# # Cross-step software pipelining of the FFN up-projection, attention output moved to other PSUM banks, and reordering on four of the five engines

A Trainium2 kernel in raw Bass, reviewed for correctness before it was run.

## The reference

~~~python
import numpy as np
import jax
import jax.numpy as jnp
def _softmax(x, axis=-1):
    return jax.nn.softmax(x, axis=axis)
def _gelu(x):
    return jax.nn.gelu(x, approximate=True)
def _silu(x):
    return jax.nn.silu(x)
def _sigmoid(x):
    return jax.nn.sigmoid(x)
def _layernorm(x, axis=-1, eps=1e-05):
    m = jnp.mean(x, axis=axis, keepdims=True)
    v = jnp.var(x, axis=axis, keepdims=True)
    return (x - m) / jnp.sqrt(v + eps)
def _scatter_add(tgt, idx, src, axis=0):
    return tgt.at[idx].add(src)
def _segment_sum(src, seg, n):
    return jax.ops.segment_sum(src, seg, n)
kernel_name = 'mk_prb_d1_jaxref_r4_2f3741'
def setup_inputs(seed: int=0):
    np.random.seed(seed)
    _w = jnp.asarray
    def _L0_attn_setup():
        import jax, jax.numpy as jnp
        import numpy as np
        B, N, C, H = (8, 1024, 256, 16)
        D = C // H
        EPS = 1e-12
        def _l2norm(x):
            n = jnp.sqrt(jnp.sum(x * x, axis=-1, keepdims=True))
            return x / jnp.maximum(n, EPS)
        key = jax.random.key(seed)
        ks = jax.random.split(key, 5)
        return {'x': jax.random.normal(ks[0], (B, N, C), dtype=jnp.float32), 'qkv_w': jax.random.normal(ks[1], (C, 3 * C), dtype=jnp.float32) * 0.02, 'qkv_b': jax.random.normal(ks[2], (3 * C,), dtype=jnp.float32) * 0.02, 'proj_w': jax.random.normal(ks[3], (C, C), dtype=jnp.float32) * 0.02, 'proj_b': jax.random.normal(ks[4], (C,), dtype=jnp.float32) * 0.02}
    _L0_attn_in = _L0_attn_setup()
    def _L0_ffn_setup():
        import jax, jax.numpy as jnp
        import numpy as np
        HIDDEN = 256
        INTER = 1024
        key = jax.random.key(seed)
        k1, k2, k3, k4, k5 = jax.random.split(key, 5)
        hidden_states = jax.random.normal(k1, (4, 512, HIDDEN), dtype=jnp.float32)
        W1 = jax.random.normal(k2, (HIDDEN, INTER), dtype=jnp.float32) * (1.0 / np.sqrt(HIDDEN))
        b1 = jax.random.normal(k3, (INTER,), dtype=jnp.float32) * 0.02
        W2 = jax.random.normal(k4, (INTER, HIDDEN), dtype=jnp.float32) * (1.0 / np.sqrt(INTER))
        b2 = jax.random.normal(k5, (HIDDEN,), dtype=jnp.float32) * 0.02
        return {'hidden_states': hidden_states, 'W1': W1, 'b1': b1, 'W2': W2, 'b2': b2}
    _L0_ffn_in = _L0_ffn_setup()
    _d = {'L0_attn_x': _L0_attn_in['x'], 'L0_attn_qkv_w': _L0_attn_in['qkv_w'], 'L0_attn_qkv_b': _L0_attn_in['qkv_b'], 'L0_attn_proj_w': _L0_attn_in['proj_w'], 'L0_attn_proj_b': _L0_attn_in['proj_b'], 'L0_ffn_W1': _L0_ffn_in['W1'], 'L0_ffn_b1': _L0_ffn_in['b1'], 'L0_ffn_W2': _L0_ffn_in['W2'], 'L0_ffn_b2': _L0_ffn_in['b2']}
    _x0 = _d['L0_attn_x']
    _d['L0_attn_x'] = jax.random.normal(jax.random.fold_in(jax.random.key(seed), 1), (8, 1024, 256), dtype=_x0.dtype)
    del _x0
    return _d
def reference(L0_attn_x, L0_attn_qkv_w, L0_attn_qkv_b, L0_attn_proj_w, L0_attn_proj_b, L0_ffn_W1, L0_ffn_b1, L0_ffn_W2, L0_ffn_b2):
    def _L0_attn_ref(x, qkv_w, qkv_b, proj_w, proj_b):
        import jax, jax.numpy as jnp
        import numpy as np
        B, N, C, H = (8, 1024, 256, 16)
        D = C // H
        EPS = 1e-12
        def _l2norm(x):
            n = jnp.sqrt(jnp.sum(x * x, axis=-1, keepdims=True))
            return x / jnp.maximum(n, EPS)
        b, n, c = x.shape
        qkv = (x @ qkv_w + qkv_b).reshape(b, n, 3, H, D)
        qkv = jnp.transpose(qkv, (2, 0, 3, 1, 4))
        q, k, v = (qkv[0], qkv[1], qkv[2])
        q = _l2norm(q)
        k = _l2norm(k)
        kv = jnp.einsum('bhnd,bhne->bhde', k, v)
        out = jnp.einsum('bhnd,bhde->bhne', q, kv)
        out = jnp.transpose(out, (0, 2, 1, 3)).reshape(b, n, c)
        return out @ proj_w + proj_b
    def _L0_ffn_ref(hidden_states, W1, b1, W2, b2):
        import jax, jax.numpy as jnp
        import numpy as np
        HIDDEN = 256
        INTER = 1024
        h = jax.nn.relu(jnp.einsum('bsh,hi->bsi', hidden_states, W1) + b1)
        return jnp.einsum('bsi,ih->bsh', h, W2) + b2
    x = L0_attn_x
    xn = _layernorm(x, axis=-1)
    x = x + _L0_attn_ref(xn, L0_attn_qkv_w, L0_attn_qkv_b, L0_attn_proj_w, L0_attn_proj_b) + _L0_ffn_ref(xn, L0_ffn_W1, L0_ffn_b1, L0_ffn_W2, L0_ffn_b2)
    return x
_drawn_inputs = setup_inputs
def setup_inputs(seed=0):
    import zlib
    import numpy as np
    out = dict(_drawn_inputs(seed))
    spreads = {}
    factors = {'L0_attn_proj_b': 6.418, 'L0_ffn_b1': 8.0, 'L0_ffn_b2': 6.418}
    for name, (base, spread) in spreads.items():
        noise = np.random.default_rng([zlib.crc32(name.encode()), seed]).standard_normal(out[name].shape)
        drawn = base * np.exp(spread * noise) if base else spread * noise
        out[name] = jnp.asarray(drawn.astype(out[name].dtype))
    for name, factor in factors.items():
        out[name] = (out[name] * factor).astype(out[name].dtype)
    return out
~~~

## The kernel before

This version passed the check below.

Parts that the change does not touch are left out, as marked.

~~~python
from contextlib import ExitStack
import numpy as np
import concourse.bass as bass
import concourse.mybir as mybir
F32, F32R = mybir.dt.float32, mybir.dt.float32r
ACT = mybir.ActivationFunctionType
ALU = mybir.AluOpType
AXIS = mybir.AxisListType
P = 128
BATCHES, TOKENS, C = 8, 1024, 256
HEADS = 16
D = C // HEADS
INTER = 1024
HALF = TOKENS // 2
TILES = HALF // P
PAIR = 2
PAIRS = TILES // PAIR
KC = C // P
JC = INTER // P
LN_EPS = 1e-5
NORM_EPS = 1e-12
RING = 4
PARTS = JC // 2
AHEAD = 2
BLOCK = 32
GROUPS = P // BLOCK
MOVES = GROUPS * GROUPS
def build(nc, x, qkv_w, qkv_b, proj_w, proj_b, w1, b1, w2, b2, out):
# ... lines 29 to 31 left out
    with ctx:
        def sb(name, shape, dtype=F32):
            return ctx.enter_context(nc.sbuf_tensor(name, shape, dtype))
        def bank(name):
            return ctx.enter_context(nc.psum_tensor(name, [P, 512], F32))
        def sem(name):
            return ctx.enter_context(nc.semaphore(name))
        w1_hi, w1_lo = (sb(f"w1_{n}", [P, KC, INTER], F32R) for n in ("hi", "lo"))
        w2_hi, w2_lo = (sb(f"w2_{n}", [P, JC, C], F32R) for n in ("hi", "lo"))
        wqk_hi, wqk_lo = (sb(f"wqk_{n}", [P, KC, 2 * C], F32R) for n in ("hi", "lo"))
        wv_hi, wv_lo = (sb(f"wv_{n}", [P, KC, C], F32R) for n in ("hi", "lo"))
# ... lines 43 to 45 left out
        bias_v = sb("bias_v", [P, KC])
        bias_h = sb("bias_h", [P, JC])
        ident = sb("ident", [P, P])
        ones = sb("ones", [P, P], F32R)
# ... lines 50 to 76 left out
        unread = sb("unread", [P, 1])
        w2_raw = sb("w2_raw", [P, JC, C])
        wvp_raw = sb("wvp_raw", [P, 2, KC, C])
        bias_ffn, ones_f32 = k_sum, bv_ks[:, 0, :]
        wqk_raw = qk[:, 0:KC, :]
        w1_raw = y_sb[:].rearrange("p u t c -> p (u t c)").rearrange("p (k n) -> p k n", k=KC)
        wv_raw, proj_raw = wvp_raw[:, 0], wvp_raw[:, 1]
        w_bank = [bank(f"w_bank{k}") for k in range(2)]
        v_bank = [bank(f"v_bank{k}") for k in range(2)]
        o_bank = [bank(f"o_bank{k}") for k in range(2)]
        g_bank = bank("g_bank")
        kv_bank = bank("kv_bank")
        ks_all = g_bank[:, 0:C]
        first_banks = [o_bank, [g_bank, kv_bank]]
        kv_raw = kv_bank[:].rearrange("p (g w n) -> p g w n", g=KC, w=2)
        x_loaded = [sem(f"x_loaded{u}") for u in range(2)]
# ... lines 93 to 109 left out
        xT_hi_done, xT_lo_done = sem("xT_hi_done"), sem("xT_lo_done")
        qk_ready, qk_biased, qk_sq_done, qk_ss_done = (sem(f"qk_{n}") for n in ("ready", "biased", "sq_done", "ss_done"))
        qk_v_done, qk_sd_done, qk_y0_done, qk_e1_done, qk_e2_done, qk_rn_done = (
            sem(f"qk_{n}_done") for n in ("v", "sd", "y0", "e1", "e2", "rn"))
        k_done, q_done = sem("k_done"), sem("q_done")
        k_hi_done, k_lo_done, k_sum_step = (sem(n) for n in ("k_hi_done", "k_lo_done", "k_sum_step"))
        ks_hi_done, ks_done = sem("ks_hi_done"), sem("ks_done")
# ... lines 117 to 120 left out
        y_ready = sem("y_ready")
        y_done = sem("y_done")
        g_hi_done, g_lo_done, kv_ready, bv_ks_done = (sem(n) for n in ("g_hi_done", "g_lo_done", "kv_ready", "bv_ks_done"))
        kv_biased, kv_sum_done, kv_masked, kv_hi_done, kv_done = (
            sem(n) for n in ("kv_biased", "kv_sum_done", "kv_masked", "kv_hi_done", "kv_done"))
        m_ready, m_hi_done, m_lo_done = sem("m_ready"), sem("m_hi_done"), sem("m_lo_done")
        o_ready, o_done = sem("o_ready"), sem("o_done")
        def wait(eng, semaphore, count):
            if not (isinstance(count, int) and count <= 0):
                eng.wait_ge(semaphore, count)
        def by_tile(columns):
# ... lines 132 to 134 left out
        def all_batches(eng, body, written_out=1):
            body(0, False)
            with eng.Fori(1, BATCHES - written_out) as b:
                body(b, False)
            for b in range(BATCHES - written_out, BATCHES):
                body(b, b == BATCHES - 1)
        block = ctx.enter_context(nc.Block())
        @block.sync
        def _(sp):
# ... lines 144 to 161 left out
            def load_y(b, u):
                if isinstance(b, int) and b == 0:
                    sp.wait_ge(w1_ready, PARTS)
                wait(sp, stored[u], 16 * b)
# ... lines 166 to 176 left out
            load_x(3, 1)
            def body(b, last):
                for u in range(2):
                    s = 2 * b + u
                    wait(sp, q_transposed, s + 1)
                    move(q_blocks, qT_lo[:, u].bitcast(F32), q_moved)
                    if u == 0:
                        load_y(b, 0)
                        load_y(b, 1)
                    if not last:
                        if not isinstance(b, int) or b < BATCHES - 2:
                            load_x(s + 4, u)
                        wait(sp, x_transposed, s + 1)
                        move(x_blocks, xT_raw[:], x_moved)
                pieces = 2 if last else 1
                tiles = TILES // pieces
                for u in range(2):
                    for n in range(pieces):
                        wait(sp, o_done, 4 * b + 2 * u + 2 // pieces * (n + 1))
                        sp.dma_start(out_halves[2 * b + u][:, n * tiles * C:(n + 1) * tiles * C],
                                     y_sb[:, u, n * tiles:(n + 1) * tiles, :].rearrange("p t c -> p (t c)")
                                     ).then_inc(stored[u], 16)
            all_batches(sp, body, 2)
            for u in range(2):
                sp.wait_ge(stored[u], 16 * (BATCHES + 1))
        @block.gpsimd
        def _(pool):
# ... lines 204 to 208 left out
            def add_bias(b, u):
                wait(pool, y_loaded[u], 16 * (b + 1))
                nc.gpsimd.tensor_tensor(y_sb[:, u], y_sb[:, u],
                                        bias_out[:].unsqueeze(1).to_broadcast([P, TILES, C]),
                                        ALU.add).then_inc(y_set, 1)
            def split_k(s):
                wait(pool, k_hi_done, s + 1)
# ... lines 216 to 218 left out
            def sum_k(s, u):
                k = qk[:, :, C:2 * C]
                wait(pool, k_done, s + 1)
                if u == 0:
                    nc.gpsimd.tensor_tensor(k_sum[:], k[:, 0], k[:, 1], ALU.add).then_inc(k_sum_step, 2)
                    rest = range(2, TILES)
                else:
                    rest = range(TILES)
                for t in rest:
                    wait(pool, k_sum_step, TILES * s + t)
                    nc.gpsimd.tensor_tensor(k_sum[:], k_sum[:], k[:, t], ALU.add).then_inc(k_sum_step, 1)
            def split_k_sum(b):
                wait(pool, kv_ready, b)
                wait(pool, ks_hi_done, b + 1)
                nc.gpsimd.tensor_tensor(ks_lo[:], k_sum[:], ks_hi[:].bitcast(F32),
                                        ALU.subtract).then_inc(ks_done, 1)
            def qT_low(s, u):
                wait(pool, qT_hi_done, KC * (s + 1))
                half = (slice(None), u)
# ... lines 238 to 268 left out
            pool.wait_ge(bias_o_loaded, 32)
            nc.gpsimd.tensor_tensor(bias_out[:], bias_out[:], bias_ffn[:], ALU.add).then_inc(bias_out_ready, 1)
            pool.wait_ge(bias_out_ready, 1)
            def body(b, last):
                first = isinstance(b, int) and b == 0
                for u in range(2):
                    s = 2 * b + u
                    split_k(s)
                    sum_k(s, u)
                    if u == 1:
                        split_k_sum(b)
                    if first and u == 0:
                        split_xn(1, 1)
                    qT_low(s, u)
                    add_bias(b, u)
                    if first and u == 0:
                        pool.wait_ge(wvp_loaded, 32)
                        nc.gpsimd.tensor_copy(wv_hi[:], wv_raw).then_inc(wvp_hi_ready, 1)
                        nc.gpsimd.tensor_copy(proj_hi[:], proj_raw).then_inc(wvp_hi_ready, 1)
                        pool.wait_ge(wvp_hi_ready, 2)
                        nc.gpsimd.tensor_tensor(wv_lo[:], wv_raw, wv_hi[:].bitcast(F32),
                                                ALU.subtract).then_inc(wvp_ready, 1)
                        nc.gpsimd.tensor_tensor(proj_lo[:], proj_raw, proj_hi[:].bitcast(F32),
                                                ALU.subtract).then_inc(wvp_ready, 1)
                    if not last:
                        split_xn(s + 2, u)
            all_batches(pool, body)
        @block.scalar
        def _(act):
            def copy(to, what):
                return nc.scalar.activation(to, what, ACT.Copy)
            def ln_sqrt(s):
                wait(act, ln_v_done, s + 1)
                nc.scalar.activation(ln_sd[:], ln_v[:], ACT.Sqrt).then_inc(ln_sd_done, 1)
            def xn_high(s, u):
                wait(act, xn_done, s + 1)
                wait(act, g_done, s - 1)
                copy(xn_hi[:, u], xn[:]).then_inc(xn_hi_done, 1)
            def k_sum_high(b):
# ... lines 308 to 314 left out
            def xT_high(s, u):
                wait(act, x_moved, 16 * MOVES * (s - 1))
                for k in range(KC):
                    copy(xT_hi[:, u, k, :], xT_raw[:, k, :]).then_inc(xT_hi_done, 1)
            def qk_square(s, t):
                wait(act, qk_biased, TILES * s + t + 1)
                wait(act, qk_ss_done, TILES * s + t - 1)
                nc.scalar.activation(qk_sq[:, t % 2, :], qk[:, t, :], ACT.Square).then_inc(qk_sq_done, 1)
            def qk_sqrt(s):
                wait(act, qk_v_done, s + 1)
                nc.scalar.activation(qk_sd[:], qk_v[:], ACT.Sqrt).then_inc(qk_sd_done, 1)
            def k_high(s):
                wait(act, k_done, s + 1)
                wait(act, g_done, s)
                copy(k_hi[:], qk[:, :, C:2 * C]).then_inc(k_hi_done, 1)
            def h_chunk(s, j):
                wait(act, h_ready, JC * s + j + 1)
                nc.scalar.activation(h_hi[:, j % RING, :], w_bank[j % 2][:], ACT.Relu, bias=bias_h[:, j:j + 1])
                nc.scalar.activation(w_bank[j % 2][:], w_bank[j % 2][:], ACT.Relu,
                                     bias=bias_h[:, j:j + 1]).then_inc(h_done, 1)
            def qT_high(s, u):
                wait(act, q_moved, 16 * MOVES * (s + 1))
                for k in range(KC):
# ... lines 338 to 351 left out
                copy(m_hi[:], g_bank[:].rearrange("p (k n) -> p k n", k=KC)).then_inc(m_hi_done, 1)
            act.wait_ge(const_set, 2)
            nc.scalar.activation(unread[:], ones_f32[:, 0:1], ACT.Sqrt)
            ln_sqrt(0)
            act.wait_ge(wqk_loaded, 16)
            copy(wqk_hi[:], wqk_raw).then_inc(wqk_hi_ready, 1)
            copy(ones[:], ones_f32).then_inc(ones_ready, 1)
            xT_high_first(0, 0)
            act.wait_ge(w1_loaded, 16)
            for part in range(PARTS):
                cols = (slice(None), slice(None), slice(part * 2 * P, (part + 1) * 2 * P))
                copy(w1_hi[cols], w1_raw[cols]).then_inc(w1_hi_ready, 1)
            ln_sqrt(1)
            qk_square(0, 0)
            qk_square(0, 1)
            act.wait_ge(w2_loaded, 16)
            for part in range(PARTS):
                rows = (slice(None), slice(part * 2, (part + 1) * 2))
                copy(w2_hi[rows], w2_raw[rows]).then_inc(w2_hi_ready, 1)
                if part < 2:
                    qk_square(0, part + 2)
            xn_high(0, 0)
            act.wait_ge(bias_h_loaded, 16)
            act.wait_ge(bias_v_loaded, 16)
            qk_sqrt(0)
            def body(b, last):
                first = isinstance(b, int) and b == 0
                for u in range(2):
                    s = 2 * b + u
                    h_chunk(s, 0)
                    h_chunk(s, 1)
                    if first and u == 0:
                        xT_high_first(1, 1)
                    k_high(s)
                    h_chunk(s, 2)
                    if first and u == 0:
                        xn_high(1, 1)
                    h_chunk(s, 3)
                    if u == 1:
                        k_sum_high(b)
                    h_chunk(s, 4)
                    if not last:
                        ln_sqrt(s + 2)
                    qT_high(s, u)
                    if u == 1:
                        g_high(b)
                    h_chunk(s, 5)
                    ahead = not (last and u == 1)
                    if ahead:
                        qk_square(s + 1, 0)
                    if not last:
                        xn_high(s + 2, u)
                    h_chunk(s, 6)
                    if ahead:
                        qk_square(s + 1, 1)
                    if u == 1:
                        scale_k_sum(b)
                    h_chunk(s, 7)
                    if ahead:
                        qk_square(s + 1, 2)
                        qk_square(s + 1, 3)
                    if u == 1:
                        m_high(b)
                    if ahead:
                        qk_sqrt(s + 1)
                    if not last:
                        xT_high(s + 2, u)
            all_batches(act, body)
        @block.vector
        def _(dve):
            def less(to, whole, high):
                return nc.vector.tensor_tensor(to, whole, high.bitcast(F32), ALU.subtract)
            def rsqrt(s, v, sd, y0, e, to, sd_done, y0_done, e1_done, e2_done, to_done):
                wait(dve, sd_done, s + 1)
                nc.vector.reciprocal(y0, sd).then_inc(y0_done, 1)
                wait(dve, y0_done, s + 1)
                nc.vector.tensor_tensor(e, v, y0, ALU.mult).then_inc(e1_done, 1)
                wait(dve, e1_done, s + 1)
                nc.vector.scalar_tensor_tensor(e, e, -0.5, y0, ALU.mult, ALU.mult).then_inc(e2_done, 1)
                wait(dve, e2_done, s + 1)
                nc.vector.scalar_tensor_tensor(to, e, 1.5, y0, ALU.add, ALU.mult).then_inc(to_done, 1)
                wait(dve, to_done, s + 1)
            def variance(s, b, u):
                first = isinstance(s, int) and s == 0
                if first:
                    wait(dve, x_first_loaded, 16)
                else:
                    wait(dve, x_loaded[u], 16 * (b + 1))
                for t in range(TILES):
                    if first and t == TILES // 2:
                        wait(dve, x_loaded[0], 16)
                    done = nc.vector.bn_stats(ln_parts[:, t, :], x_sb[:, u, t, :])
                done.then_inc(ln_parts_done, 1)
                wait(dve, ln_parts_done, s + 1)
                even, odd = ln_parts[:, :, 0:3], ln_parts[:, :, 3:6]
                nc.vector.tensor_tensor(ln_sum[:], even[:, :, 1], odd[:, :, 1], ALU.add)
                nc.vector.tensor_tensor(ln_dif[:], even[:, :, 1], odd[:, :, 1], ALU.subtract)
                nc.vector.tensor_tensor(ln_m2[:], even[:, :, 2], odd[:, :, 2], ALU.add).then_inc(ln_sums_done, 1)
                wait(dve, ln_sums_done, s + 1)
                nc.vector.tensor_scalar(ln_mean[:], ln_sum[:], 0.5, None, ALU.mult)
                nc.vector.tensor_scalar(ln_m2[:], ln_m2[:], 1.0 / C, LN_EPS, ALU.mult, ALU.add)
                nc.vector.scalar_tensor_tensor(ln_dif[:], ln_dif[:], 0.25, ln_dif[:], ALU.mult,
                                               ALU.mult).then_inc(ln_terms_done, 1)
                wait(dve, ln_terms_done, s + 1)
                nc.vector.tensor_tensor(ln_v[:], ln_m2[:], ln_dif[:], ALU.add).then_inc(ln_v_done, 1)
                wait(dve, ln_v_done, s + 1)
            def normalise(s, u):
                rsqrt(s, ln_v[:], ln_sd[:], ln_y0[:], ln_e[:], ln_rstd[:],
                      ln_sd_done, ln_y0_done, ln_e1_done, ln_e2_done, ln_rstd_done)
                if isinstance(s, int) and s <= 2:
                    wait(dve, xT_ready, KC * s)
                else:
                    wait(dve, x_transposed, s - 2)
                wait(dve, xn_split_done, s)
                for t in range(TILES):
                    done = nc.vector.tensor_scalar(xn[:, t, :], x_sb[:, u, t, :], ln_mean[:, t:t + 1],
                                                   ln_rstd[:, t:t + 1], ALU.subtract, ALU.mult)
                done.then_inc(xn_done, 1)
            def transpose_blocks(to, token_major, done):
                for a in range(PAIRS):
                    pair = token_major[:, a * PAIR:(a + 1) * PAIR, :].rearrange("p b (k j c) -> p b k j c", k=KC, c=BLOCK)
                    last = nc.vector.transpose(to[:, :, :, a].rearrange("p j k c b -> p b k j c"), pair)
                last.then_inc(done, 1)
            def transpose_x(s):
                wait(dve, xn_done, s + 1)
                wait(dve, x_moved, 16 * MOVES * (s - 2))
                transpose_blocks(x_blocks, xn[:], x_transposed)
            def transpose_q(s):
                wait(dve, q_done, s + 1)
                wait(dve, q_moved, 16 * MOVES * s)
                transpose_blocks(q_blocks, qk[:, :, 0:C], q_transposed)
            def xT_low_first(s, u):
                for k in range(KC):
                    wait(dve, xT_hi_done, KC * s + k + 1)
                    less(by_tile(xT_lo[:, u, k, :]), in_pairs(first_banks[u][k][:]),
                         by_tile(xT_hi[:, u, k, :])).then_inc(xT_lo_done, 1)
            def xT_low(s, u):
                for k in range(KC):
                    wait(dve, xT_hi_done, KC * s + k + 1)
                    less(xT_lo[:, u, k, :], xT_raw[:, k, :], xT_hi[:, u, k, :]).then_inc(xT_lo_done, 1)
            def add_qk_bias(s, t):
                if t == 0:
                    wait(dve, q_transposed, s)
                    wait(dve, k_lo_done, s)
                    wait(dve, k_sum_step, TILES * s)
                wait(dve, qk_ready, TILES * s + t + 1)
                nc.vector.tensor_tensor(qk[:, t, :], v_bank[t % 2][:], bias_qk[:], ALU.add).then_inc(qk_biased, 1)
            def sum_squares(s, t):
                wait(dve, qk_sq_done, TILES * s + t + 1)
                nc.vector.tensor_reduce(qk_v[:, t, :], qk_sq[:, t % 2, :].rearrange("p (h d) -> p h d", d=D),
                                        AXIS.X, ALU.add).then_inc(qk_ss_done, 1)
            def bound(s):
                wait(dve, qk_ss_done, TILES * (s + 1))
                nc.vector.tensor_scalar(qk_v[:], qk_v[:], NORM_EPS * NORM_EPS, None, ALU.max).then_inc(qk_v_done, 1)
            def norms(s):
                wait(dve, qk_v_done, s + 1)
                rsqrt(s, qk_v[:], qk_sd[:], qk_y0[:], qk_e[:], qk_rn[:],
                      qk_sd_done, qk_y0_done, qk_e1_done, qk_e2_done, qk_rn_done)
            def divide(n, done):
                part = qk[:, :, n * C:(n + 1) * C].rearrange("p t (h d) -> p t h d", d=D)
                by = qk_rn[:, :, n * HEADS:(n + 1) * HEADS].unsqueeze(3).to_broadcast([P, TILES, HEADS, D])
                nc.vector.tensor_tensor(part, part, by, ALU.mult).then_inc(done, 1)
            def h_low(s, j):
                wait(dve, h_done, JC * s + j + 1)
                less(h_lo[:, j % RING, :], w_bank[j % 2][:], h_hi[:, j % RING, :]).then_inc(h_lo_done, 1)
            def g_low(b):
                wait(dve, g_hi_done, b + 1)
                less(g_lo, g_bank[:].rearrange("p (k n) -> p k n", k=KC), g_hi).then_inc(g_lo_done, 1)
            def mask_kv(b):
                wait(dve, bv_ks_done, b + 1)
                nc.vector.tensor_tensor(kv[:], kv_raw[:, :, 0, :], bv_ks[:], ALU.add).then_inc(kv_biased, 1)
                wait(dve, kv_biased, b + 1)
                nc.vector.tensor_tensor(kv[:], kv_raw[:, :, 1, :], kv[:], ALU.add).then_inc(kv_sum_done, 1)
                wait(dve, kv_sum_done, b + 1)
                nc.vector.tensor_tensor(kv[:], kv[:], head_mask[:], ALU.mult).then_inc(kv_masked, 1)
                wait(dve, kv_masked, b + 1)
                nc.vector.tensor_copy(kv_hi[:], kv[:]).then_inc(kv_hi_done, 1)
                wait(dve, kv_hi_done, b + 1)
                less(kv_lo[:], kv[:], kv_hi[:]).then_inc(kv_done, 1)
# ... lines 531 to 533 left out
            def add_ffn(b, n):
                wait(dve, y_ready, 2 * b + n + 1)
                wait(dve, y_set, 2 * b + 1)
                tiles = y_sb[:, 0, 2 * n:2 * n + 2, :].rearrange("p t c -> p (t c)")
                nc.vector.tensor_tensor(tiles, o_bank[n][:], tiles, ALU.add).then_inc(y_done, 1)
            def add_attention(b, n):
                u, pair = n // 2, n % 2
                wait(dve, o_ready, 4 * b + n + 1)
                if u == 0:
                    wait(dve, y_done, 2 * b + n + 1)
                else:
                    wait(dve, y_set, 2 * b + 2)
                y = y_sb[:, u, 2 * pair:2 * pair + 2, :].rearrange("p t c -> p (t c)")
                nc.vector.tensor_tensor(y, (o_bank if u else w_bank)[pair][:], y, ALU.add).then_inc(o_done, 1)
            variance(0, 0, 0)
            normalise(0, 0)
            dve.wait_ge(wqk_hi_ready, 1)
            less(wqk_lo[:], wqk_raw, wqk_hi[:]).then_inc(wqk_ready, 1)
            xT_low_first(0, 0)
            variance(1, 0, 1)
            dve.wait_ge(bias_qk_loaded, 16)
            for t in range(TILES):
                add_qk_bias(0, t)
                if t:
                    sum_squares(0, t - 1)
            sum_squares(0, TILES - 1)
            bound(0)
            normalise(1, 1)
            def body(b, last):
                first = isinstance(b, int) and b == 0
                for u in range(2):
                    s = 2 * b + u
                    ahead = not (last and u == 1)
                    if first or u == 1:
                        norms(s)
                        divide(1, k_done)
                    h_low(s, 0)
                    if first and u == 0:
                        xT_low_first(1, 1)
                    elif ahead:
                        xT_low(s + 1, 1 - u)
                    h_low(s, 1)
                    divide(0, q_done)
                    h_low(s, 2)
                    transpose_q(s)
                    h_low(s, 3)
                    if ahead:
                        add_qk_bias(s + 1, 0)
                    if not last:
                        variance(s + 2, b + 1, u)
                    h_low(s, 4)
                    if ahead:
                        sum_squares(s + 1, 0)
                    if not last:
                        normalise(s + 2, u)
                    if u == 1:
                        g_low(b)
                    if not last:
                        transpose_x(s + 2)
                    h_low(s, 5)
                    if ahead:
                        add_qk_bias(s + 1, 1)
                        sum_squares(s + 1, 1)
                    h_low(s, 6)
                    if u == 1:
                        mask_kv(b)
                    if ahead:
                        add_qk_bias(s + 1, 2)
                        sum_squares(s + 1, 2)
                    h_low(s, 7)
                    if ahead:
                        add_qk_bias(s + 1, 3)
                        sum_squares(s + 1, 3)
                        bound(s + 1)
                    if u == 1:
                        m_low(b)
                        add_attention(b, 0)
                        add_attention(b, 1)
                        if not last:
                            norms(s + 1)
                            divide(1, k_done)
                        add_attention(b, 2)
                        add_attention(b, 3)
                    else:
                        add_ffn(b, 0)
                        add_ffn(b, 1)
            all_batches(dve, body)
        @block.tensor
        def _(pe):
            def product(to, left, right, first=True, last=True, shared=False):
                nc.tensor.matmul(to, left[0], right[0], start=first, stop=False, skip_group_check=shared)
                nc.tensor.matmul(to, left[0], right[1], start=False, stop=False, skip_group_check=shared)
                return nc.tensor.matmul(to, left[1], right[0], start=False, stop=last, skip_group_check=shared)
            def tile(t):
                return slice(t * P, (t + 1) * P)
            def of_tile(columns, t):
                first = t // PAIR * P * PAIR + t % PAIR
                return columns[:, first:(t // PAIR + 1) * P * PAIR:PAIR]
            def transpose_x(s, u):
                wait(pe, xn_done, s + 1)
                for k in range(KC):
                    for t in range(TILES):
                        done = nc.tensor.transpose(first_banks[u][k][:, tile(t)], xn[:, t, k * P:(k + 1) * P], ident[:])
                    done.then_inc(xT_ready, 1)
            def query_key(s, u, t):
                if t == 0:
                    wait(pe, xT_hi_done, KC * (s + 1))
                    wait(pe, xT_lo_done, KC * (s + 1))
                wait(pe, qk_biased, TILES * s + t - 1)
                for k in range(KC):
                    done = product(v_bank[t % 2][:],
                                   (of_tile(xT_hi[:, u, k, :], t), of_tile(xT_lo[:, u, k, :], t)),
                                   (wqk_hi[:, k, :], wqk_lo[:, k, :]), k == 0, k == KC - 1)
                done.then_inc(qk_ready, 1)
            def ffn_up(s, batch, u, j):
                if j < 2 and u == 0:
                    wait(pe, o_done, 4 * batch - 3 + j)
                if isinstance(s, int) and s == 0:
                    wait(pe, w1_ready, j // 2 + 1)
                wait(pe, h_lo_done, JC * s + j - 1)
                for k in range(KC):
                    done = product(w_bank[j % 2][:],
                                   (w1_hi[:, k, tile(j)], w1_lo[:, k, tile(j)]),
                                   (xT_hi[:, u, k, :], xT_lo[:, u, k, :]), k == 0, k == KC - 1)
                done.then_inc(h_ready, 1)
            def ffn_down(s, batch, u, j):
                if j == 0:
                    if u == 0:
                        wait(pe, o_done, 4 * batch)
                    else:
                        wait(pe, y_done, 2 * batch + 2)
                if isinstance(s, int) and s == 0:
                    wait(pe, w2_ready, j // 2 + 1)
                wait(pe, h_lo_done, JC * s + j + 1)
                r = j % RING
                for t in range(TILES):
                    to = o_bank[t // 2][:, (t % 2) * C:(t % 2 + 1) * C]
                    done = product(to, (of_tile(h_hi[:, r, :], t), of_tile(h_lo[:, r, :], t)),
                                   (w2_hi[:, j, :], w2_lo[:, j, :]),
                                   j == 0 and t % 2 == 0, j == JC - 1 and u == 0, shared=True)
                    if j == JC - 1 and u == 0 and t % 2:
                        done.then_inc(y_ready, 1)
            def gather(s, b, u):
                wait(pe, xn_split_done, s + 1)
                wait(pe, k_hi_done, s + 1)
                wait(pe, k_lo_done, s + 1)
                if u == 0:
                    wait(pe, m_lo_done, b)
                if isinstance(s, int) and s == 0:
                    wait(pe, xT_lo_done, 2 * KC)
                for t in range(TILES):
                    for k in range(KC):
# ... lines 686 to 690 left out
            def key_value(b):
                wait(pe, ks_done, b + 1)
                wait(pe, g_lo_done, b + 1)
                wait(pe, kv_sum_done, b)
                nc.tensor.matmul(ks_all, ones[:], ks_hi[:], start=True, stop=False)
                nc.tensor.matmul(ks_all, ones[:], ks_lo[:], start=False, stop=True)
# ... lines 697 to 701 left out
                        done = nc.tensor.matmul(kv_raw[:, g, 0, :], wv_lo[:, k, heads], g_hi[:, k, heads],
                                                start=False, stop=g == KC - 1 and k == KC - 1, skip_group_check=True)
                done.then_inc(kv_ready, 1)
            def project(b):
                wait(pe, kv_done, b + 1)
                for g in range(KC):
                    done = product(g_bank[:, g * C:(g + 1) * C], (kv_hi[:, g, :], kv_lo[:, g, :]),
                                   (proj_hi[:, g, :], proj_lo[:, g, :]))
                done.then_inc(m_ready, 1)
            def attend(b):
                wait(pe, m_lo_done, b + 1)
                wait(pe, qT_lo_done, 2 * b + 1)
                for t in range(2 * TILES):
                    second = t >= TILES
                    if t == TILES:
                        wait(pe, qT_lo_done, 2 * b + 2)
                    u = 1 if second else 0
                    bank_of = (o_bank if second else w_bank)[t % TILES // 2]
                    for g in range(KC):
                        done = product(bank_of[:, (t % 2) * C:(t % 2 + 1) * C],
                                       (of_tile(qT_hi[:, u, g, :], t % TILES), of_tile(qT_lo[:, u, g, :], t % TILES)),
                                       (m_hi[:, g, :], m_lo[:, g, :]),
                                       g == 0 and not second, g == KC - 1, shared=second)
                    if t % 2:
                        done.then_inc(o_ready, 1)
            def keep_warm(count):
                for _ in range(count):
                    nc.tensor.matmul(kv_bank[:, 0:P], ident[:], ident[:], start=True, stop=True)
            pe.wait_ge(const_set, 4)
            keep_warm(17)
            transpose_x(0, 0)
            keep_warm(7)
            pe.wait_ge(wqk_ready, 1)
            for t in range(TILES):
                query_key(0, 0, t)
            def body(b, last):
                first = isinstance(b, int) and b == 0
                for u in range(2):
                    s = 2 * b + u
                    ahead = not (last and u == 1)
                    for j in range(AHEAD):
                        ffn_up(s, b, u, j)
                    if first and u == 0:
                        transpose_x(1, 1)
                    for j in range(JC):
                        if j + AHEAD < JC:
                            ffn_up(s, b, u, j + AHEAD)
                        ffn_down(s, b, u, j)
                        if j == 1 and ahead:
                            query_key(s + 1, 1 - u, 0)
                        if j == 2:
                            gather(s, b, u)
                        if j in (3, 4, 5) and ahead:
                            query_key(s + 1, 1 - u, j - 2)
                        if j == 4 and u == 1:
                            if first:
                                pe.wait_ge(wvp_ready, 2)
                                pe.wait_ge(ones_ready, 1)
                            key_value(b)
                        if j == 6 and u == 1:
                            project(b)
                attend(b)
            all_batches(pe, body)
INPUTS = {"L0_attn_x": "x", "L0_attn_qkv_w": "qkv_w", "L0_attn_qkv_b": "qkv_b", "L0_attn_proj_w": "proj_w",
          "L0_attn_proj_b": "proj_b", "L0_ffn_W1": "w1", "L0_ffn_b1": "b1", "L0_ffn_W2": "w2", "L0_ffn_b2": "b2"}
def kernel(**inputs):
# ... lines 768 to 771 left out
    for name, short in INPUTS.items():
        arrays[short] = np.ascontiguousarray(inputs[name])
        tensors[short] = nc.dram_tensor(short, arrays[short].shape, mybir.dt.from_np(arrays[short].dtype),
                                        kind="ExternalInput").ap()
    tensors["out"] = nc.dram_tensor("out", arrays["x"].shape, F32, kind="ExternalOutput").ap()
# ... lines 777 to 779 left out
~~~

## The change

The change keeps TensorE fed across step boundaries. The first two `ffn_up` chunks of step s+1 are issued during chunks 6 and 7 of step s, and ScalarE and VectorE process those chunks early as well. To free `w_bank` for this, the first half of `attend` now accumulates in `v_bank`, and the waits on `o_done`, `y_done` and `qk_biased` move to the places where each bank is really reused. The opening step gets its own order, and `qT_high`, `qT_low`, `mask_kv` and the squares are shifted off the critical path.

~~~diff
--- before.py
+++ after.py
@@ -278,9 +278,8 @@
                     if u == 1:
                         split_k_sum(b)
                     if first and u == 0:
                         split_xn(1, 1)
-                    qT_low(s, u)
                     add_bias(b, u)
                     if first and u == 0:
                         pool.wait_ge(wvp_loaded, 32)
                         nc.gpsimd.tensor_copy(wv_hi[:], wv_raw).then_inc(wvp_hi_ready, 1)
@@ -291,8 +290,9 @@
                         nc.gpsimd.tensor_tensor(proj_lo[:], proj_raw, proj_hi[:].bitcast(F32),
                                                 ALU.subtract).then_inc(wvp_ready, 1)
                     if not last:
                         split_xn(s + 2, u)
+                    qT_low(s, u)
             all_batches(pool, body)
         @block.scalar
         def _(act):
             def copy(to, what):
@@ -360,9 +360,8 @@
             act.wait_ge(w1_loaded, 16)
             for part in range(PARTS):
                 cols = (slice(None), slice(None), slice(part * 2 * P, (part + 1) * 2 * P))
                 copy(w1_hi[cols], w1_raw[cols]).then_inc(w1_hi_ready, 1)
-            ln_sqrt(1)
             qk_square(0, 0)
             qk_square(0, 1)
             act.wait_ge(w2_loaded, 16)
             for part in range(PARTS):
@@ -373,48 +372,57 @@
             xn_high(0, 0)
             act.wait_ge(bias_h_loaded, 16)
             act.wait_ge(bias_v_loaded, 16)
             qk_sqrt(0)
+            ln_sqrt(1)
+            h_chunk(0, 0)
+            h_chunk(0, 1)
             def body(b, last):
                 first = isinstance(b, int) and b == 0
                 for u in range(2):
                     s = 2 * b + u
-                    h_chunk(s, 0)
-                    h_chunk(s, 1)
-                    if first and u == 0:
+                    opening = first and u == 0
+                    ahead = not (last and u == 1)
+                    if opening:
+                        k_high(s)
+                    h_chunk(s, 2)
+                    if not opening:
+                        k_high(s)
+                    h_chunk(s, 3)
+                    if opening:
                         xT_high_first(1, 1)
-                    k_high(s)
-                    h_chunk(s, 2)
-                    if first and u == 0:
                         xn_high(1, 1)
-                    h_chunk(s, 3)
+                    elif ahead:
+                        qk_square(s + 1, 0)
                     if u == 1:
                         k_sum_high(b)
                     h_chunk(s, 4)
                     if not last:
                         ln_sqrt(s + 2)
-                    qT_high(s, u)
                     if u == 1:
                         g_high(b)
-                    h_chunk(s, 5)
-                    ahead = not (last and u == 1)
-                    if ahead:
-                        qk_square(s + 1, 0)
                     if not last:
                         xn_high(s + 2, u)
+                    h_chunk(s, 5)
+                    if ahead:
+                        if opening:
+                            qk_square(s + 1, 0)
+                        qk_square(s + 1, 1)
                     h_chunk(s, 6)
+                    qT_high(s, u)
                     if ahead:
-                        qk_square(s + 1, 1)
+                        qk_square(s + 1, 2)
                     if u == 1:
                         scale_k_sum(b)
                     h_chunk(s, 7)
                     if ahead:
-                        qk_square(s + 1, 2)
                         qk_square(s + 1, 3)
+                        h_chunk(s + 1, 0)
+                        qk_sqrt(s + 1)
                     if u == 1:
                         m_high(b)
                     if ahead:
-                        qk_sqrt(s + 1)
+                        h_chunk(s + 1, 1)
                     if not last:
                         xT_high(s + 2, u)
             all_batches(act, body)
         @block.vector
@@ -543,71 +551,83 @@
                     wait(dve, y_done, 2 * b + n + 1)
                 else:
                     wait(dve, y_set, 2 * b + 2)
                 y = y_sb[:, u, 2 * pair:2 * pair + 2, :].rearrange("p t c -> p (t c)")
-                nc.vector.tensor_tensor(y, (o_bank if u else w_bank)[pair][:], y, ALU.add).then_inc(o_done, 1)
+                nc.vector.tensor_tensor(y, (o_bank if u else v_bank)[pair][:], y, ALU.add).then_inc(o_done, 1)
             variance(0, 0, 0)
             normalise(0, 0)
             dve.wait_ge(wqk_hi_ready, 1)
             less(wqk_lo[:], wqk_raw, wqk_hi[:]).then_inc(wqk_ready, 1)
             xT_low_first(0, 0)
-            variance(1, 0, 1)
             dve.wait_ge(bias_qk_loaded, 16)
             for t in range(TILES):
                 add_qk_bias(0, t)
                 if t:
                     sum_squares(0, t - 1)
             sum_squares(0, TILES - 1)
             bound(0)
+            variance(1, 0, 1)
+            norms(0)
+            divide(1, k_done)
             normalise(1, 1)
+            h_low(0, 0)
+            h_low(0, 1)
             def body(b, last):
                 first = isinstance(b, int) and b == 0
                 for u in range(2):
                     s = 2 * b + u
+                    opening = first and u == 0
                     ahead = not (last and u == 1)
-                    if first or u == 1:
+                    if u == 1:
                         norms(s)
                         divide(1, k_done)
-                    h_low(s, 0)
-                    if first and u == 0:
+                    if ahead and not opening:
+                        xT_low(s + 1, 1 - u)
+                    h_low(s, 2)
+                    divide(0, q_done)
+                    transpose_q(s)
+                    h_low(s, 3)
+                    if opening:
                         xT_low_first(1, 1)
                     elif ahead:
-                        xT_low(s + 1, 1 - u)
-                    h_low(s, 1)
-                    divide(0, q_done)
-                    h_low(s, 2)
-                    transpose_q(s)
-                    h_low(s, 3)
-                    if ahead:
                         add_qk_bias(s + 1, 0)
                     if not last:
                         variance(s + 2, b + 1, u)
                     h_low(s, 4)
-                    if ahead:
+                    if ahead and not opening:
                         sum_squares(s + 1, 0)
                     if not last:
                         normalise(s + 2, u)
                     if u == 1:
                         g_low(b)
                     if not last:
                         transpose_x(s + 2)
                     h_low(s, 5)
+                    if opening:
+                        add_qk_bias(s + 1, 0)
                     if ahead:
                         add_qk_bias(s + 1, 1)
+                    if opening:
+                        sum_squares(s + 1, 0)
+                    if ahead:
                         sum_squares(s + 1, 1)
                     h_low(s, 6)
-                    if u == 1:
-                        mask_kv(b)
                     if ahead:
                         add_qk_bias(s + 1, 2)
                         sum_squares(s + 1, 2)
                     h_low(s, 7)
+                    if u == 1:
+                        mask_kv(b)
                     if ahead:
                         add_qk_bias(s + 1, 3)
                         sum_squares(s + 1, 3)
                         bound(s + 1)
+                        h_low(s + 1, 0)
                     if u == 1:
                         m_low(b)
+                    if ahead:
+                        h_low(s + 1, 1)
+                    if u == 1:
                         add_attention(b, 0)
                         add_attention(b, 1)
                         if not last:
                             norms(s + 1)
@@ -634,9 +654,11 @@
                 for k in range(KC):
                     for t in range(TILES):
                         done = nc.tensor.transpose(first_banks[u][k][:, tile(t)], xn[:, t, k * P:(k + 1) * P], ident[:])
                     done.then_inc(xT_ready, 1)
-            def query_key(s, u, t):
+            def query_key(s, u, t, batch=0):
+                if t < 2 and u == 1:
+                    wait(pe, o_done, 4 * batch - 3 + t)
                 if t == 0:
                     wait(pe, xT_hi_done, KC * (s + 1))
                     wait(pe, xT_lo_done, KC * (s + 1))
                 wait(pe, qk_biased, TILES * s + t - 1)
@@ -644,11 +666,9 @@
                     done = product(v_bank[t % 2][:],
                                    (of_tile(xT_hi[:, u, k, :], t), of_tile(xT_lo[:, u, k, :], t)),
                                    (wqk_hi[:, k, :], wqk_lo[:, k, :]), k == 0, k == KC - 1)
                 done.then_inc(qk_ready, 1)
-            def ffn_up(s, batch, u, j):
-                if j < 2 and u == 0:
-                    wait(pe, o_done, 4 * batch - 3 + j)
+            def ffn_up(s, u, j):
                 if isinstance(s, int) and s == 0:
                     wait(pe, w1_ready, j // 2 + 1)
                 wait(pe, h_lo_done, JC * s + j - 1)
                 for k in range(KC):
@@ -656,18 +676,18 @@
                                    (w1_hi[:, k, tile(j)], w1_lo[:, k, tile(j)]),
                                    (xT_hi[:, u, k, :], xT_lo[:, u, k, :]), k == 0, k == KC - 1)
                 done.then_inc(h_ready, 1)
             def ffn_down(s, batch, u, j):
-                if j == 0:
-                    if u == 0:
-                        wait(pe, o_done, 4 * batch)
-                    else:
-                        wait(pe, y_done, 2 * batch + 2)
                 if isinstance(s, int) and s == 0:
                     wait(pe, w2_ready, j // 2 + 1)
                 wait(pe, h_lo_done, JC * s + j + 1)
                 r = j % RING
                 for t in range(TILES):
+                    if j == 0 and t % 2 == 0:
+                        if u == 0:
+                            wait(pe, o_done, 4 * batch - 1 + t // 2)
+                        else:
+                            wait(pe, y_done, 2 * batch + 1 + t // 2)
                     to = o_bank[t // 2][:, (t % 2) * C:(t % 2 + 1) * C]
                     done = product(to, (of_tile(h_hi[:, r, :], t), of_tile(h_lo[:, r, :], t)),
                                    (w2_hi[:, j, :], w2_lo[:, j, :]),
                                    j == 0 and t % 2 == 0, j == JC - 1 and u == 0, shared=True)
@@ -710,14 +730,16 @@
                 done.then_inc(m_ready, 1)
             def attend(b):
                 wait(pe, m_lo_done, b + 1)
                 wait(pe, qT_lo_done, 2 * b + 1)
+                if not (isinstance(b, int) and b == BATCHES - 1):
+                    wait(pe, qk_biased, TILES * (2 * b + 3))
                 for t in range(2 * TILES):
                     second = t >= TILES
                     if t == TILES:
                         wait(pe, qT_lo_done, 2 * b + 2)
                     u = 1 if second else 0
-                    bank_of = (o_bank if second else w_bank)[t % TILES // 2]
+                    bank_of = (o_bank if second else v_bank)[t % TILES // 2]
                     for g in range(KC):
                         done = product(bank_of[:, (t % 2) * C:(t % 2 + 1) * C],
                                        (of_tile(qT_hi[:, u, g, :], t % TILES), of_tile(qT_lo[:, u, g, :], t % TILES)),
                                        (m_hi[:, g, :], m_lo[:, g, :]),
@@ -733,27 +755,39 @@
             keep_warm(7)
             pe.wait_ge(wqk_ready, 1)
             for t in range(TILES):
                 query_key(0, 0, t)
+            for j in range(AHEAD):
+                ffn_up(0, 0, j)
             def body(b, last):
                 first = isinstance(b, int) and b == 0
                 for u in range(2):
                     s = 2 * b + u
+                    opening = first and u == 0
                     ahead = not (last and u == 1)
-                    for j in range(AHEAD):
-                        ffn_up(s, b, u, j)
-                    if first and u == 0:
-                        transpose_x(1, 1)
                     for j in range(JC):
                         if j + AHEAD < JC:
-                            ffn_up(s, b, u, j + AHEAD)
+                            ffn_up(s, u, j + AHEAD)
+                        elif ahead:
+                            ffn_up(s + 1, 1 - u, j + AHEAD - JC)
                         ffn_down(s, b, u, j)
-                        if j == 1 and ahead:
-                            query_key(s + 1, 1 - u, 0)
-                        if j == 2:
+                        if j == 1 and opening:
+                            transpose_x(1, 1)
+                        if j == 1 and ahead and not opening:
+                            query_key(s + 1, 1 - u, 0, b)
+                        if j == (3 if opening else 2):
                             gather(s, b, u)
-                        if j in (3, 4, 5) and ahead:
-                            query_key(s + 1, 1 - u, j - 2)
+                        if j == 3 and not opening and ahead:
+                            query_key(s + 1, 1 - u, 1, b)
+                        if j == 4 and opening:
+                            query_key(s + 1, 1 - u, 0, b)
+                            query_key(s + 1, 1 - u, 1, b)
+                        if j == 4 and not opening and ahead:
+                            query_key(s + 1, 1 - u, 2, b)
+                        if j == 5 and opening:
+                            query_key(s + 1, 1 - u, 2, b)
+                        if j == 5 and ahead:
+                            query_key(s + 1, 1 - u, 3, b)
                         if j == 4 and u == 1:
                             if first:
                                 pe.wait_ge(wvp_ready, 2)
                                 pe.wait_ge(ones_ready, 1)
~~~

## The check

The check is the build for the chip, then a run in the instruction-level simulator with its race detector on. The run must end, and the outputs must be finite and agree with the reference within bounds. The ways it can end:

A. it passes
B. a data race: two accesses to the same memory (SBUF, PSUM or DRAM) that nothing orders, a PSUM bank conflict among them
C. a semaphore race: a wait that different increments can meet, or an increment or clear that is not ordered with a wait and can change what the wait sees
D. deadlock or hang: instructions wait on each other for ever, whether the build finds the cycle, the simulator stops, or the run times out
E. NaN or inf turns up in an output or on the way
F. wrong values: finite, but they differ from the reference by more than the check allows
G. a read of memory that was never written or still holds another tile's data, or an access out of bounds
H. the build refuses the kernel: no space, an operand or instruction that the hardware rules do not allow, or a check of the builder such as low-precision accumulation
I. the chip stops the program with an error

## The review, before the run

**v_bank (new owner pair), the riskiest move.** `attend(b)` writes `v_bank` after `query_key(2b+2)`. `wait(pe, qk_biased, TILES * (2 * b + 3))` equals all four `add_qk_bias(2b+2)`.
- DVE issues those four before `add_attention(b, 0)`, so there is no cycle.
- For b=7 the wait is skipped. The last reader is `add_qk_bias(15, 3)` in step 14, and `m_lo_done` 8 covers it.
- The next writer is `query_key(2b+1, 1, t, b)`. It waits `o_done` ≥ 4b-3+t, which is exactly `add_attention(b-1, t)`. Tiles 2 and 3 are covered by `qk_biased`.
- For b=0 the counts are negative and are skipped, rightly.

**w_bank.** On PE only `ffn_up` writes it now. `h_lo_done >= JC*s+j-1` is chunk j-2 done. For (s+1, 0) that is 8s+7, chunk 6; for (s+1, 1) it is 8s+8, chunk 7. Both chunks need `ffn_up` 6 and 7, issued at j=4 and 5, so likely nothing hangs.

**o_bank.** `4*batch - 1 + t//2` matches `add_attention(b-1, 2)` and `(b-1, 3)`. `2*batch + 1 + t//2` matches `add_ffn(b, 0)` and `(b, 1)`. The start matmul at t=0 or t=2 clears only its own bank.

**h ring of 4.** `ffn_up` of chunk n follows `ffn_down` of chunk n-3, across the step boundary too, so slot n-4 is free.

**xT buffers.**
- `xT_high(s+2)` still follows `h_chunk(s, 7)`, hence all `ffn_up(s)`.
- `xT_low(s+1)` follows `h_low(s-1, 7)`.
- `xT_raw` is refilled only after `transpose_x(s+2)`, which DVE issues after `xT_low(s+1)`.
- `ffn_up(s+1, 0)` at j=6 inherits the xT waits of `query_key(s+1, ., 0)` at j=1, or j=4 in the opening.

**Counts.**
- Chunks 0 and 1 come from the prelude or the previous step, 2 to 7 from the step, on PE, ACT and DVE alike; step 15 issues none ahead.
- `norms`, `bound`, `qk_square`, `sum_squares` and `add_qk_bias` each still occur once per step and tile, opening included.

**Opening.**
- ACT `qk_sqrt(0)`, `ln_sqrt(1)` matches DVE `bound(0)`, `variance(1, 0, 1)`, `norms(0)`, `normalise(1, 1)`.
- `transpose_x(1, 1)` at j=1 needs only `xn_done` 2. `gather(0)` at j=3 needs `xT_lo_done` 4, which DVE supplies after `h_low(0, 3)`.
- `query_key(1, 1, 2)` and `(1, 1, 3)` at j=5 need `qk_biased` 5 and 6, both issued after `h_low(0, 5)`.

**mask_kv after h_low(s, 7).** `project` at j=6 waits `kv_done`. Chunk 7 was issued at j=5, and `scale_k_sum` precedes `h_chunk(s, 7)` on ACT with `kv_ready` from j=4. No cycle. `m_high` follows `qk_sqrt(s+1)`, which needs only `bound(s+1)`, which DVE issues before `m_low`.

**Pool.** `qT_low` last waits on `qT_high` after chunk 6. `split_xn(s+2)` before it needs `xn_high(s+2)`, issued after chunk 4. Only `attend` consumes `qT_lo_done`.

**qT reuse.** The move into `qT_lo` follows `transpose_q(s)`, which DVE issues after the previous batch's four `add_attention`. The earlier `attend` has therefore finished reading both halves.

**Same-engine VectorE hazards.** Moved pairs keep an explicit wait: `q_done` before `transpose_q`, `qk_v_done` in `norms`, `xn_done` before `transpose_x`, `y_done` in `add_attention`.

**Numerics.** Products and sums are the same. Two start groups in the halves of one `v_bank` are safe: by the Trainium skill's "PSUM — Partial Sum Buffer", a start clears bits, not data, and the first half is complete by then.

**Least trust.** `qT_high` used to stand in front of `g_high` and so put a `q_moved` wait before it; now it comes later. `g_hi` and `g_lo` are used without `[:]`, so they may be views of another buffer. If they shared `q_blocks`, this would be a race. Sharing `k_hi`/`k_lo` or `m_hi`/`m_lo` remains ordered through PE. Their definition and the body of `g_high` are not shown. The space estimate does not force an alias, since everything separate comes to about 204 of 213 thousand bytes per partition.

Chances: A 80%, B 9%, C 2%, D 4%, E 1%, F 2%, G 1%, H 1%, I 0%.
Forecast: A

## The result

The version passed the check. It also gave the right result on a Trainium2 chip.

## An earlier try

An earlier version of this change deadlocked:

~~~text
DeadlockException: Deadlock detected!
simulate(): machine quiescent with 39 timeline(s) still parked — deadlock:
  core 0 I-1077: parked on SemWait { wait: SyncWait { sync_type: semaphore, id: 146, ant_name: Some("qk_sq_done"), wait_mode: sem_ge_imm, wait_value: Some(1), wait_reg: None }, receive_overhead_ns: 7 }
  core 0 I-1079: parked on DeviceAcquire { device: Engine { engine: DVE, component: WAIT_STAGE }, role: OTHER, parts: DeviceParts { mask: 65535, mode: 0 } }
  core 0 I-1081: parked on DeviceAcquire { device: Engine { engine: DVE, component: WAIT_STAGE }, role: OTHER, parts: DeviceParts { mask: 65535, mode: 0 } }
  core 0 I-1083: parked on DeviceAcquire { device: Engine { engine: DVE, component: WAIT_STAGE }, role: OTHER, parts: DeviceParts { mask: 65535, mode: 0 } }
  core 0 I-1085: parked on DeviceAcquire { device: Engine { engine: DVE, component: WAIT_STAGE }, role: OTHER, parts: DeviceParts { mask: 65535, mode: 0 } }
  core 0 I-1087: parked on DeviceAcquire { device: Engine { engine: DVE, component: WAIT_STAGE }, role: OTHER, parts: DeviceParts { mask: 65535, mode: 0 } }
[cut]
~~~

From that version to this one:

~~~diff
--- before.py
+++ after.py
@@ -355,31 +355,31 @@
             ln_sqrt(0)
             act.wait_ge(wqk_loaded, 16)
             copy(wqk_hi[:], wqk_raw).then_inc(wqk_hi_ready, 1)
             copy(ones[:], ones_f32).then_inc(ones_ready, 1)
             xT_high_first(0, 0)
             act.wait_ge(w1_loaded, 16)
             for part in range(PARTS):
                 cols = (slice(None), slice(None), slice(part * 2 * P, (part + 1) * 2 * P))
                 copy(w1_hi[cols], w1_raw[cols]).then_inc(w1_hi_ready, 1)
-            ln_sqrt(1)
             qk_square(0, 0)
             qk_square(0, 1)
             act.wait_ge(w2_loaded, 16)
             for part in range(PARTS):
                 rows = (slice(None), slice(part * 2, (part + 1) * 2))
                 copy(w2_hi[rows], w2_raw[rows]).then_inc(w2_hi_ready, 1)
                 if part < 2:
                     qk_square(0, part + 2)
             xn_high(0, 0)
             act.wait_ge(bias_h_loaded, 16)
             act.wait_ge(bias_v_loaded, 16)
             qk_sqrt(0)
+            ln_sqrt(1)
             h_chunk(0, 0)
             h_chunk(0, 1)
             def body(b, last):
                 first = isinstance(b, int) and b == 0
                 for u in range(2):
                     s = 2 * b + u
                     opening = first and u == 0
                     ahead = not (last and u == 1)
                     if opening:
~~~

## Why

**Prelude order between ScalarE and VectorE.** The earlier try decides this place, because the only difference printed is where ScalarE runs `ln_sqrt(1)`.

- VectorE, same in both versions: `add_qk_bias(0, 0)`, `add_qk_bias(0, 1)`, `sum_squares(0, 0)`, the remaining tiles, `bound(0)`, then `variance(1, 0, 1)`.
- ScalarE, earlier try: `ln_sqrt(1)`, then `qk_square(0, 0)`.

`sum_squares(0, 0)` waits for `qk_sq_done` at `TILES * 0 + 0 + 1` = 1, which is the value parked in the tool text. Only `qk_square(0, 0)` can supply it, and that stood behind `ln_sqrt(1)`. That one waits for `ln_v_done` at 2, which `variance(1, 0, 1)` supplies, behind `sum_squares(0, 0)`. The ScalarE half is read from the code, since the printed list is cut.

In the kernel before, `variance(1, 0, 1)` came ahead of `add_qk_bias(0, 0)`, so the old ScalarE order was right there. This version moves `ln_sqrt(1)` behind `qk_sqrt(0)`. ScalarE then follows VectorE's order: squares, `bound(0)`, `variance(1, 0, 1)`, then `norms(0)` and `normalise(1, 1)`.

**w_bank.** `ffn_up` of chunks 0 and 1 of step s+1 is now issued at j = 6 and 7, ahead of `attend(b)` when u is 1. The line `wait(pe, h_lo_done, JC * s + j - 1)` gives 8s+7 and 8s+8 for them, which are chunks 6 and 7 of step s. Had `attend` kept `w_bank`, `m_lo_done` would not have protected chunk 1, because VectorE runs `h_low(s + 1, 1)` after `m_low(b)`. An unread chunk could be overwritten (not run).

**v_bank.** `attend(b)` comes after `query_key(2b+2)`. `wait(pe, qk_biased, TILES * (2 * b + 3))` covers its four readers. For b = 7 the wait is skipped. There `qk_square(15, 3)` waits for `qk_biased` 64 and precedes `h_chunk(15, 0)` on ScalarE. `ffn_down(15, ...)` then waits through `h_lo_done`, so TensorE is past that point before `attend(7)`. The next writer waits for `o_done` at `4 * batch - 3 + t`, exactly `add_attention(b-1, t)`. TensorE has by then already waited for `o_done` 4b-1 and 4b in `ffn_down` of step 2b at j = 0, ahead of these tiles at j = 1 and 3, so by the code one less here would not by itself expose the bank (not run).

**o_bank.** `4 * batch - 1 + t // 2` matches `add_attention(b-1, 2)` and `(b-1, 3)`. `2 * batch + 1 + t // 2` matches the two `add_ffn` calls of the batch. Each start touches only its own bank.

**mask_kv after `h_low(s, 7)`.** `project(b)` at j = 6 waits for `kv_done`. Chunk 7 was issued at j = 5, so VectorE can reach `mask_kv`. Placed after `h_low(s + 1, 1)` it would hang: that chunk is issued at j = 7, behind `project` (not run).

**Opening.** `query_key(1, 1, 2)` waits for `qk_biased` 5, and VectorE issues that add after `h_low(0, 5)`. Chunk 5 is issued at j = 3 and this tile at j = 5, so no cycle forms. At j = 2 one would (not run).

**Not settled.** No run tests the bank waits with one left out, so no run shows which of them are strictly needed. The `qk_biased` wait in `attend` may be redundant, since VectorE runs `m_low(b)` after those adds. The bodies of `gather`, `m_low`, `g_high` and `scale_k_sum`, and the buffers behind `g_hi` and `g_lo`, are partly or wholly left out. For these only the pass speaks.

## On a chip

The result reports a right answer on a Trainium2 chip, so for that run the simulator's pass carried over. The Trainium skill's "PSUM — Partial Sum Buffer" says that bank collisions are not arbitrated and that misplaced accumulation starts give wrong numbers with no error, so an ordering that held only by timing could still differ elsewhere. Nothing shown tells how many chip runs were made.

## The review in hindsight

The forecast of A was right. The step that mattered most is the line under "Opening" pairing ScalarE's `qk_sqrt(0)`, `ln_sqrt(1)` with VectorE's `bound(0)`, `variance(1, 0, 1)`, `norms(0)`, `normalise(1, 1)`. The earlier try deadlocked at exactly this place, with `ln_sqrt(1)` ahead of the squares.

The bank arithmetic also holds: 4b-3+t for `v_bank`, 8s+7 and 8s+8 for `w_bank`, and 4b-1+t//2 for `o_bank`. So does the argument that chunk 7 at j = 5 keeps `mask_kv` out of a cycle.

One real weakness is emphasis. The pairing got a single line, and the waits behind it (`qk_sq_done` 1 against `ln_v_done` 2) were not written out. The least-trusted place was instead a possible alias whose definition is not printed, and a data race got 9% against 4% for deadlock. The code gave more cause to worry about in-order queues: the change reorders four of the five (the SP queue is untouched), and one such move had to be matched on another engine.

## What to carry to other kernels

When work is moved earlier or later in one engine's in-order queue, find every other engine that exchanges semaphores with it and check that both queues meet the shared events in a compatible order. Write the pairs out with their wait values, in the one-time prelude as well as in the loop body: here a single square root left ahead of the squares, after its producer had moved behind the sums that wait for those squares, stopped the run. When a PSUM bank changes owner, recompute each wait count from the exact last reader, and check the trips where the wait is skipped separately.
